# A change to a kernel

A Trainium2 kernel in raw Bass. Each change is traced through the code before it is run; then its result is given, and at the end why.

## The inputs

From the reference program:

~~~python
kernel_name = 'mk_macaron_d2_jaxref_r8_a1fea6'
~~~

The reference program's inputs, by name, type and shape:

~~~text
L0_attn_x: float32 [2, 1024, 128]
L0_attn_Wq: float32 [128, 128]
L0_attn_bq: float32 [128]
L0_attn_Wk: float32 [128, 128]
L0_attn_bk: float32 [128]
L0_attn_Wv: float32 [128, 1024]
L0_attn_bv: float32 [1024]
L0_attn_gamma: float32 [128]
L0_attn_beta: float32 [128]
L0_ffn_W_r: float32 [128, 128]
L0_ffn_W_k: float32 [128, 128]
L0_ffn_W_v: float32 [128, 128]
L0_ffn_mu_r: float32 [128]
L0_ffn_mu_k: float32 [128]
L1_attn_Wq: float32 [128, 128]
L1_attn_Wk: float32 [128, 128]
L1_attn_Wv: float32 [128, 128]
L1_attn_Wbeta: float32 [8, 128]
L1_attn_bbeta: float32 [8]
L1_attn_Walpha: float32 [8, 128]
L1_attn_balpha: float32 [8]
L1_attn_Wo: float32 [128, 128]
L1_attn_bo: float32 [128]
L1_ffn_Wr: float32 [128, 16]
L1_ffn_br: float32 [16]
L1_ffn_W1: float32 [16, 128, 128]
L1_ffn_b1: float32 [16, 128]
L1_ffn_g1: float32 [16, 128]
L1_ffn_be1: float32 [16, 128]
L1_ffn_W2: float32 [16, 128, 128]
L1_ffn_b2: float32 [16, 128]
~~~

## The kernel

This version passes the check below. Parts that the changes do not touch are left out, as marked.

~~~python
from contextlib import ExitStack
import concourse.bass as bass
from concourse import mybir
F32 = mybir.dt.float32
BF16 = mybir.dt.bfloat16
I32 = mybir.dt.int32
ACT = mybir.ActivationFunctionType
ALU = mybir.AluOpType
AX = mybir.AxisListType
P = 128
B, S = 2, 1024
NT = B * S // P
# ... lines 13 to 40 left out
def build(nc, A):
    with ExitStack() as ctx:
# ... lines 43 to 75 left out
        ps = ctx.enter_context(nc.psum_tensor("ps", [P, 8, 512], F32))
# ... lines 77 to 132 left out
        class Steps:
# ... lines 134 to 146 left out
            def finish(self, chain):
                while not self.advance(chain):
                    pass
# ... lines 150 to 154 left out
        class Chain:
            def __init__(self, steps):
                self.steps, self.last = steps, 0
# ... lines 158 to 174 left out
        def rsqrt(vs, out, v, n, at=12, ti=0):
# ... lines 176 to 185 left out
        def norm_vector_stats(dve, vs, n, half, double, apply=True):
# ... lines 187 to 221 left out
        def norm_tensor(pe, n, half, groups=(0, 1)):
            pe.wait_ge(n.xl_v, n.applied[half] + 1)
            pe.wait_ge(n.xl_a, n.applied[half] + 1)
            for g in groups:
# ... lines 226 to 230 left out
        def raw_tensor(pe, i, b, ready, groups=(0, 1)):
            for g in groups:
# ... lines 233 to 238 left out
        def raw_scalar(act, i, b, groups=(0, 1)):
            for g in groups:
# ... lines 241 to 339 left out
        def ffn_vector_add(dve, vs, f, half, quads=(0, 1)):
# ... lines 341 to 401 left out
        for o in range(NO):
            for k in range(32):
                ring.append(("mp", o, k))
                if k == TURN_AFTER and o > BY_PRODUCT:
                    ring.append(("turn", o - 1, 0))
        ring.append(("turn", NO - 1, 0))
        turn_at = {o: i for i, (kind, o, k) in enumerate(ring) if kind == "turn"}
# ... lines 409 to 428 left out
        def att_tensor_qk(pe, half, i, groups=(0, 1)):
# ... lines 430 to 434 left out
            for g in groups:
                ins = pe.matmul(ps[:, (0 if half else 2 * i) + g, :], wc(("att_q", "att_k")[i]),
                                xt[:, half, PAD + 512 * g:PAD + 512 * (g + 1)], start=True, stop=True)
            if 1 in groups:
# ... lines 439 to 456 left out
        def att_tensor_select(pe, i):
            h, first, parts, at, _ = select_of(i)
# ... lines 459 to 465 left out
            for c in range(3):
                one, two = parts[2 * c], parts[2 * c + 1]
                out = ps[32 * c:32 * c + 32, SELECT_BANKS[i % 2], :]
                if one == two:
                    ins = pe.matmul(out, a_sel[:, h, 16:48], a_parts[:, first + one, at:at + 512], start=True, stop=True)
                else:
                    pe.matmul(out, a_sel[:, h, 32:64], a_parts[:, first + one, at:at + 512], start=True, stop=False)
                    ins = pe.matmul(out, a_sel[:, h, 0:32], a_parts[:, first + two, at:at + 512], start=False, stop=True)
# ... lines 474 to 520 left out
        def att_sync_back(sp, b, i, quad, first=0):
# ... lines 522 to 525 left out
            for part, n in runs:
                sp.dma_start(dst[at:at + DK * n, b, hs, first:],
                             scratch[b, i, hs, part:part + n].rearrange("h k d s -> (k d) h s")[:, :, first:])\
                    .then_inc(a.stack[2 * b + quad], 16)
                at += DK * n
        def att_sync_negmax_rows(sp, first, last):
            for o in range(first, last):
# ... lines 533 to 558 left out
        def att_tensor(pe, between, ahead, summed):
# ... lines 560 to 621 left out
            for step in range(NSC // 4):
                o, i = step // 8, step % 8
                for h4 in range(4):
# ... lines 625 to 634 left out
                    between(pe, 4 * step + h4)
            values(NSC // 4 - 1)
            summed(pe)
            turn_out(NO - 1)
        def att_vector(dve, vs, between, in_last_octet, copied):
# ... lines 640 to 646 left out
            def ring_units(upto):
                while done.ring < upto:
# ... lines 649 to 669 left out
                    between(dve, u)
# ... lines 671 to 700 left out
        def att_scalar(act, between):
            for i in range(2):
                act.wait_ge(a.stored[i], 48)
            for n in range(NSC):
                o, step = n // 32, n // 4
                between(act, n)
# ... lines 707 to 720 left out
            between(act, NSC)
# ... lines 722 to 744 left out
        NTL = 2 * S // P + NE - 1
        NGR = (NTL + 3) // 4
        LEAD = 3
# ... lines 748 to 771 left out
        t_xg = arena_f(0, B, NGR, 4, P)
# ... lines 773 to 784 left out
        class Moe:
# ... lines 786 to 791 left out
            gs, gsel = sem("e_scales_summed"), sem("e_scales_in")
            rows_sent = [sem(f"e_rows_sent{b}") for b in range(B)]
            added = sem("e_x_added")
            def __init__(self, i, b, n, banks):
# ... lines 796 to 798 left out
                self.turn = i // B + 1
                self.all_sent = 16 * 2 * TB * (i // B + 1)
        class t:
            xg = [sem(f"t_rows_loaded{g}") for g in range(NGR)]
            xt, xtc = sem("t_rows_turned"), sem("t_rows_in")
            h, sq, sqr = sem("t_hidden"), sem("t_squared"), sem("t_squares_summed")
            z, zt, ac = sem("t_normed"), sem("t_normed_turned"), sem("t_gelu")
# ... lines 806 to 808 left out
        def tiles_in(g):
            return min(4, NTL - 4 * (g % NGR))
        def moe_tensor_logits(pe, m, groups=(0, 1), js=(0, 1, 2, 3)):
            b = m.b
            for g in groups:
# ... lines 814 to 906 left out
            nc.scalar.activation(d, d, ACT.Tanh, scale=0.5).then_inc(m.gap, 1)
        def moe_scalar_scales(act, m):
            act.wait_ge(m.gs, m.i + 1)
            nc.scalar.activation(r_sel[m.b].rearrange("p a b -> p (a b)"), ps[:, m.logit_bank, 256:320], ACT.Copy)\
                .then_inc(m.gsel, 1)
        def moe_pool_send(pool, m):
            n, b = m.n, m.b
            pool.wait_ge(n.xl_a, n.applied[b] + 1)
            pool.wait_ge(n.xl_v, n.applied[b] + 1)
            pool.wait_ge(m.slot, m.i + 1)
            pool.wait_ge(s_clean, 32 * B)
            for k in range(2):
                for j in range(TB):
                    pool.indirect_dma_start(
                        out=rows_in[b], out_offset=bass.IndirectOffsetOnAxis(ap=r_slot[b][:, k * TB + j:k * TB + j + 1], axis=0),
                        in_=xl[:, TB * b + j, :], in_offset=None).then_inc(m.sent, 16)
                if k == 0:
                    moe_pool_bias(pool, m)
        def moe_pool_bias(pool, m):
            pool.wait_ge(m.tix, m.i + 1)
            pool.wait_ge(s_b1row, 32)
            if m.i:
                pool.wait_ge(Moe.rows_got[1 - m.b], 48 * ((m.i - 1) // B + 1))
            pool.indirect_dma_start(out=r_bias[0:32].rearrange("p w i f -> p (w i f)"), out_offset=None,
                                    in_=bias_parts.rearrange("e w i f -> e (w i f)"),
                                    in_offset=bass.IndirectOffsetOnAxis(ap=r_tix[m.b][0:32], axis=0)).then_inc(m.bias, 16)
        def moe_pool_fetch(pool, m):
            b, i = m.b, m.i
            for k in range(4):
                pool.wait_ge(t.ys[k], 16 * 2 * (i + 1))
            for q in range(4):
                if i:
                    pool.wait_ge(t.yg[q], 64 * i)
                for j in (2 * q, 2 * q + 1):
                    for k in range(2):
                        pool.indirect_dma_start(
                            out=t_yg[:, b, k, j, :], out_offset=None, in_=rows_out[b],
                            in_offset=bass.IndirectOffsetOnAxis(ap=r_slot[b][:, k * TB + j:k * TB + j + 1], axis=0))\
                            .then_inc(t.yg[q], 16)
        def moe_sync_load(sp, m, g):
            b, u = m.b, NGR * m.i + g
            if g == 0:
                sp.wait_ge(m.sent, m.all_sent)
            if u >= NGR:
                sp.wait_ge(t.xt, u - NGR + 1)
            k = tiles_in(g)
            sp.dma_start(t_xg[:, b, g, 0:k, :],
                         rows_in[b].rearrange("(j p) c -> p j c", p=P)[:, 4 * g:4 * g + k, :]).then_inc(t.xg[g], 16)
        def moe_sync_bias(sp, m):
            sp.wait_ge(m.bias, 16 * m.turn)
            for i in range(3):
                sp.dma_start(brow[8 * i:8 * i + 8, m.b, :, :, :], r_bias[0:32, :, i, :]).then_inc(m.brow, 16)
        def moe_scalar_store(act, m, g):
            b, u = m.b, NGR * m.i + g
            act.wait_ge(t.yc, u + 1)
            k = tiles_in(g)
            act.dma_start(rows_out[b].rearrange("(j p) c -> p j c", p=P)[:, 4 * g:4 * g + k, :],
                          t_y[:, u % 4, 0:k, :]).then_inc(t.ys[u % 4], 16)
        def moe_sync(sp, pair):
            for m in pair:
# ... lines 967 to 973 stand in the diff
            def turn_in(u):
                m, g = pair[(u - u0) // NGR], (u - u0) % NGR
                pe.wait_ge(t.xg[g], 16 * (m.i + 1))
                if u >= u0 + 2:
                    pe.wait_ge(t.xtc, u - 1)
                for j in range(tiles_in(g)):
                    ins = pe.transpose(ps[:, TURN_IN_BANKS[u % 2], j * P:(j + 1) * P], t_xg[:, m.b, g, j, :], cc("ident"))
                ins.then_inc(t.xt, 1)
            def hidden(u):
                m, g = pair[(u - u0) // NGR], (u - u0) % NGR
                k = tiles_in(g)
                if g == 0:
                    pe.wait_ge(m.tab, m.i + 1)
                    pe.wait_ge(m.brow, 48 * m.turn)
                regs = [pe.alloc_register(f"e{u}_{j}") for j in range(4)]
                pe.load(regs, r_tab[m.b][0:1, 4 * g:4 * g + 4])
                at = [pe.snap(r, min_val=0, max_val=(NE - 1) * P) for r in regs]
                where[u] = regs, at
                pe.wait_ge(t.xtc, u + 1)
                if u >= u0 + 4:
                    pe.wait_ge(t.z, u - 3)
                bank = HIDDEN_BANKS[u % 4]
                pe.matmul(ps[:, bank, :], pick[:, g, :], brow[:, m.b, :, 0, :], start=True, stop=False)
                for j in range(k):
                    ins = pe.matmul(ps[:, bank, j * P:(j + 1) * P], t_xt[:, u % 2, j * P:(j + 1) * P],
                                    w1[:, :, :].rearrange("c e f -> c (e f)")[:, bass.ds(at[j], P)], start=False, stop=(j == k - 1))
                ins.then_inc(t.h, 1)
            def turn(u):
                g = (u - u0) % NGR
                pe.wait_ge(t.z, u + 1)
                for j in range(tiles_in(g)):
                    ins = pe.transpose(ps[:, turn_bank(last - u), j * P:(j + 1) * P], t_z[:, u % 4, j, :], cc("ident"))
                ins.then_inc(t.zt, 1)
            def out(u):
                m, g = pair[(u - u0) // NGR], (u - u0) % NGR
                k = tiles_in(g)
                pe.wait_ge(t.ac, u + 1)
                bank = out_bank(last - u)
                if u == last - 1:
                    pe.wait_ge(t.yc, u - 1)
                elif u >= u0 + 1 and u != last - 2:
                    pe.wait_ge(t.yc, u)
                regs, at = where.pop(u)
                pe.matmul(ps[:, bank, :], pick[:, g, :], brow[:, m.b, :, 1, :], start=True, stop=False)
                for j in range(k):
                    ins = pe.matmul(ps[:, bank, j * P:(j + 1) * P], t_a[:, u % 2, j * P:(j + 1) * P],
                                    w2[:, :, :].rearrange("c e f -> c (e f)")[:, bass.ds(at[j], P)], start=False, stop=(j == k - 1))
                ins.then_inc(t.y, 1)
                for r in regs:
                    pe.free_register(r)
            def routed(m):
                pe.wait_ge(m.slot, m.i + 1)
                pe.wait_ge(m.pick, m.i + 1)
                pe.wait_ge(m.gsel, m.i + 1)
            routed(pair[0])
            turn_in(u0)
            for u in range(u0, u0 + LEAD):
# ... lines 1031 to 1038 stand in the diff
                hidden(u + LEAD)
                out(u)
            turn(last - 3)
            turn(last - 2)
            out(last - 3)
            turn(last - 1)
            out(last - 2)
            out(last - 1)
        def turn_bank(left):
# ... lines 1048 to 1054 stand in the diff
                k = tiles_in(u)
                act.wait_ge(t.xt, u + 1)
                if u >= u0 + 2:
                    act.wait_ge(t.h, u - 1)
                nc.scalar.activation(t_xt[:, u % 2, 0:P * k], ps[:, TURN_IN_BANKS[u % 2], 0:P * k], ACT.Copy).then_inc(t.xtc, 1)
            def squares(u):
                k = tiles_in(u)
                act.wait_ge(t.h, u + 1)
                if u >= u0 + 2:
                    act.wait_ge(t.sqr, u - 1)
                nc.scalar.activation(t_sq[:, u % 2, 0:k, :], ps[:, HIDDEN_BANKS[u % 4], 0:P * k].rearrange("p (j f) -> p j f", f=P),
                                     ACT.Square).then_inc(t.sq, 1)
            def gelu(u):
                m, g = pair[(u - u0) // NGR], (u - u0) % NGR
                act.wait_ge(t.zt, u + 1)
                if u >= u0 + 2:
                    act.wait_ge(t.y, u - 1)
                for j in range(tiles_in(g)):
                    k = 4 * g + j
                    ins = nc.scalar.activation(t_a[:, u % 2, j * P:(j + 1) * P], ps[:, turn_bank(last - u), j * P:(j + 1) * P], ACT.Gelu,
                                               bias=r_sel[m.b][:, 1, k:k + 1], scale=r_sel[m.b][:, 0, k:k + 1])
                ins.then_inc(t.ac, 1)
            def out_in(u):
                k = tiles_in(u)
                act.wait_ge(t.y, u + 1)
                if u >= 4:
                    act.wait_ge(t.ys[u % 4], 16 * (u // 4))
                nc.scalar.activation(t_y[:, u % 4, 0:k, :], ps[:, out_bank(last - u), 0:P * k].rearrange("p (j f) -> p j f", f=P), ACT.Copy)\
                    .then_inc(t.yc, 1)
            for u in range(u0, u0 + LEAD + 1):
                rows(u)
                if u < u0 + LEAD:
                    squares(u)
# ... lines 1088 to 1096 stand in the diff
                squares(u + LEAD)
                out_in(u)
            gelu(last - 3)
            store(last - 4)
            gelu(last - 2)
            out_in(last - 3)
            gelu(last - 1)
            store(last - 3)
            out_in(last - 2)
# ... lines 1106 to 1112 stand in the diff
                dve.wait_ge(t.sq, u + 1)
                at, pos = place(u)
                nc.vector.tensor_reduce(t_ss[:, at, pos:pos + k], t_sq[:, u % 2, 0:k, :], AX.X, ALU.add).then_inc(t.sqr, 1)
            def place(u):
                return (u + 1) // 2 % 2, 4 * ((u + 1) % 2)
            def rstds(first, last):
                at, pos = place(first)
                k = 4 * (last - first) + tiles_in(last)
                v = t_ss[:, at, pos:pos + k]
                yield vs.mark(nc.vector.tensor_scalar(v, v, 1.0 / P, EPS, ALU.mult, ALU.add))
                yield from rsqrt(vs, t_rs[:, at, pos:pos + k], v, k, at=16, ti=1)
            def scaled(u):
                k = tiles_in(u)
                at, pos = place(u)
                if u >= u0 + 4:
                    dve.wait_ge(t.zt, u - 3)
                nc.vector.tensor_tensor(
                    t_z[:, u % 4, 0:k, :], ps[:, HIDDEN_BANKS[u % 4], 0:P * k].rearrange("p (j f) -> p j f", f=P),
# ... lines 1131 to 1143 stand in the diff
            dve.wait_ge(m.gate, m.i + 1)
            for q in range(4):
                dve.wait_ge(t.yg[q], 64 * (m.i + 1))
                for j in (2 * q, 2 * q + 1):
                    xq = x[:, TB * b + j, :]
                    ins = nc.vector.scalar_tensor_tensor(out=xq, in0=t_yg[:, b, 0, j, :], scalar=r_e[b][:, 0, j:j + 1], in1=xq,
                                                         op0=ALU.mult, op1=ALU.add)
                vs.step(ins)
                for j in (2 * q, 2 * q + 1):
                    xq = x[:, TB * b + j, :]
                    ins = nc.vector.scalar_tensor_tensor(out=xq, in0=t_yg[:, b, 1, j, :], scalar=r_e[b][:, 1, j:j + 1], in1=xq,
                                                         op0=ALU.mult, op1=ALU.add)
                ins.then_inc(m.added, 1)
            dve.wait_ge(m.added, 4 * (m.i + 1))
        NG = 2 * NH
        l_qm = [arena_f(0, 4, S), arena_f(8192, 4, S)]
        l_k = [arena_f(4096, TB, P), arena_f(24576, TB, P)]
        l_kt = [arena_f(5120, S), arena_f(25600, S)]
        l_qt = [arena_f(6144, S), arena_f(26624, S)]
        l_te = [arena_f(7168, TB, P), arena_f(12288, TB, P)]
        l_ot = [arena_f(14336, TB, P), arena_f(13312, TB, P)]
        l_dqt = [arena_f(4096, S), arena_f(24576, S)]
        l_vp = arena_f(20480, NT, NH, 2 * DK)
        l_as = [arena_f(17408, NH, P), arena_f(18432, NH, P)]
        l_gate = [route_f(0, TB, NG), arena_f(27648, TB, NG)]
        l_ln = [route_f(128, TB, NH), arena_f(27776, TB, NH)]
        l_dk = [route_f(192, TB, NH), arena_f(27840, TB, NH)]
        l_tot = [route_f(256, TB, NH), arena_f(27904, TB, NH)]
        l_dq = [route_f(320, TB, NH), arena_f(27968, TB, NH)]
        l_r2 = small[:, 23, 0:NT]
        l_et = small[:, 22, 0:NT]
        l_rope = arena_f(28032, 2, 2 * S)
        l_s = xl
        l_wp = [wvs, bvs]
        FRONT = {"turn": 0, "ab": 2, "k": 3, "cum": 7, "q": 8, "kt": 12, "v": 14, "kv": 16, "dqt": 18}
        FRONT_BANKS = [(4, 5, 6, 7), (6, 7)]
        class l:
            tables = sem("l_rope_tables")
            sums, centred, swapped = sem("l_weight_sums"), sem("l_weights_centred"), sem("l_weights_swapped")
            tp, xt = sem("l_x_turned"), sem("l_x_in")
            ab, ab_in, gate = sem("l_gate_products"), sem("l_gates_scaled"), sem("l_gates")
            sig, bet, ln = sem("l_sigmoids"), sem("l_beta"), sem("l_ln_beta")
            cum, dec, dqs, dqr = sem("l_sums"), sem("l_decays"), sem("l_query_decay"), sem("l_query_decay_spread")
            kp, kr, kd = sem("l_k_products"), sem("l_k_times_table"), sem("l_k_roped")
            qp, qr, qd, qm = sem("l_q_products"), sem("l_q_times_table"), sem("l_q_roped"), sem("l_q_by_head")
            kt, ktc = sem("l_k_turned"), sem("l_k_in")
            vps, vp, clear = sem("l_v_products"), sem("l_values_spread"), sem("l_values_cleared")
            dqt, dqtc = sem("l_query_decay_turned"), sem("l_query_decay_in")
            kv, te, s = sem("l_kv"), sem("l_kv_in"), sem("l_states")
            sc, as_ = sem("l_scores"), sem("l_scores_masked")
            o, oc = sem("l_out"), sem("l_out_in")
            done, y = sem("l_projected"), sem("l_x_added")
        def front_bank(b, kind, i):
            banks = FRONT_BANKS[b]
            return banks[(FRONT[kind] + i) % len(banks)]
        def front_in(b, step):
            kind = max((k for k in FRONT if FRONT[k] <= step), key=lambda k: FRONT[k])
            i = step - FRONT[kind]
            return {"turn": (l.xt, 2 * b + i + 1), "ab": (l.ab_in, b + 1), "k": (l.kr, 4 * b + i + 1), "cum": (l.dec, 3 * b + 3),
                    "q": (l.qr, 4 * b + i + 1), "kt": (l.ktc, 2 * b + i + 1), "v": (l.vp, 4 * b + 2 * i + 2),
# ... lines 1204 to 1220 left out
        def lin_pool_swap(pool):
            pool.wait_ge(l.centred, 2)
            for name, dst in zip(("q", "k"), l_wp):
                src = lin_weight(name).rearrange("p (i two) -> p i two", two=2)
                out = dst[:, :].rearrange("p (i two) -> p i two", two=2)
# ... lines 1226 to 1228 left out
        class LinTensor:
# ... lines 1230 to 1239 left out
            def turn(self, g):
                bank = self.bank("turn", g)
                self.pe.wait_ge(self.m.added, 4 * self.m.i + 2 * g + 2)
                for j in range(4):
                    ins = self.pe.transpose(ps[:, bank, j * P:(j + 1) * P], x[:, TB * self.b + 4 * g + j, :], cc("ident"))
                ins.then_inc(l.tp, 1)
# ... lines 1246 to 1282 left out
            def kv(self, g):
                bank = self.bank("kv", g)
                self.pe.wait_ge(l.vp, 4 * self.b + 2 * g + 2)
                for j in range(4):
                    t = 4 * g + j
                    v = l_vp[:, TB * self.b + t, :, :].rearrange("p (i two) (a d) -> p i (two a) d", two=2, a=2)[:, :, 0::3, :]
# ... lines 1289 to 1331 left out
        def lin_tensor(pe, m, routing, last):
            l0, l1 = LinTensor(pe, 0, m[0]), LinTensor(pe, 1, m[1])
            l0.turn(0)
            l0.turn(1)
# ... lines 1336 to 1354 left out
            l1.turn(0)
            l1.turn(1)
# ... lines 1357 to 1399 left out
        class LinScalar:
            def __init__(self, act, b):
                self.act, self.b = act, b
            def x_in(self, g):
                self.act.wait_ge(l.tp, 2 * self.b + g + 1)
                nc.scalar.activation(xt[:, self.b, PAD + 512 * g:PAD + 512 * (g + 1)], ps[:, front_bank(self.b, "turn", g), :],
# ... lines 1406 to 1449 left out
        class LinVector:
# ... lines 1451 to 1498 left out
            def v(self, g):
# ... lines 1500 to 1504 left out
                src = ps[:, front_bank(b, "v", g), :].rearrange("p (t i two d) -> p t i two d", t=4, two=2, d=DK)
                dst = l_vp[:, ts, :, :].rearrange("p t (i two) d -> p t i two d", two=2)
                scale = l_dk[b][:, 4 * g:4 * g + 4, :].rearrange("p t (i two) -> p t i two", two=2)
# ... lines 1508 to 1540 left out
            def out_in(self, half):
                g = 2 * self.b + half
                self.dve.wait_ge(l.o, 4 * g + 4)
                self.dve.wait_ge(l.dqtc, g + 1)
                nc.vector.tensor_tensor(l_ot[self.b][:, 4 * half:4 * half + 4, :].rearrange("p a b -> p (a b)"), ps[:, 4 + g % 2, :],
                                        l_dqt[self.b][:, 512 * half:512 * (half + 1)], ALU.mult).then_inc(l.oc, 1)
# ... lines 1547 to 1551 left out
        def lin_vector(dve, vs, m, n, after, m5):
# ... lines 1553 to 1564 left out
            vs.finish(Chain(l0.states()))
# ... lines 1566 to 1568 left out
            norms = Chain(norm_vector_stats(dve, vs, n, 1, False, False))
# ... lines 1570 to 1575 left out
            vs.finish(norms)
# ... lines 1577 to 1580 left out
            l0.out_in(0)
# ... lines 1582 to 1591 left out
            l0.out_in(1)
# ... lines 1593 to 1596 left out
            norms = Chain(norm_vector_stats(dve, vs, after, 0, False))
            for _ in range(4):
                vs.advance(norms)
            vs.finish_both(Chain(l1.states()), norms)
            l1.mask(0)
            l1.mask(1)
            vs.finish(Chain(moe_vector_gap(dve, vs, m5[0])))
            l1.mask(2)
            l1.mask(3)
            vs.finish(Chain(moe_vector_slots(dve, vs, m5[0])))
            l1.mask(4)
            l1.out_in(0)
# ... lines 1609 to 1612 left out
            l1.out_in(1)
            dve.wait_ge(l.y, 3)
            norms = Chain(norm_vector_stats(dve, vs, after, 1, False))
# ... lines 1616 to 1621 left out
            vs.finish(Chain(moe_vector_gap(dve, vs, m5[1])))
            vs.finish(norms)
            vs.finish(Chain(moe_vector_slots(dve, vs, m5[1])))
# ... lines 1625 to 1632 left out
        m3 = [Moe(b, b, n3, ((4, 1), (6, 7))[b]) for b in range(B)]
        m5 = [Moe(2 + b, b, n5, (6, 7)) for b in range(B)]
        block = ctx.enter_context(nc.Block())
        @block.sync
        def _(sp):
# ... lines 1638 to 1642 left out
            sp.dma_start(row[:, :], A["rows"].to_broadcast([P, RTOTAL])).then_inc(s_w, 16)
# ... lines 1644 to 1679 left out
            moe_sync(sp, m3)
            sp.dma_start(l_vp.rearrange("p t h d -> p (t h d)").rearrange("p (a b) -> p a b", b=256),
                         bc(zerof[:, :].unsqueeze(1), [P, 16, 256])).then_inc(l.clear, 16)
            moe_sync(sp, m5)
# ... lines 1684 to 1700 left out
        def _(pool):
# ... lines 1702 to 1723 left out
            moe_pool_send(pool, m3[0])
            moe_pool_send(pool, m3[1])
            moe_pool_fetch(pool, m3[0])
            moe_pool_fetch(pool, m3[1])
            moe_pool_send(pool, m5[0])
            moe_pool_send(pool, m5[1])
            moe_pool_fetch(pool, m5[0])
            moe_pool_fetch(pool, m5[1])
# ... lines 1732 to 1744 left out
        def tensor_in_attention(pe, n):
# ... lines 1746 to 1757 left out
            if 252 <= n < 256:
                pe.wait_ge(a.done, NO - 1)
                moe_tensor_logits(pe, m3[0], ((n - 252) // 2,), HALVES[n % 2])
# ... lines 1761 to 1775 left out
        def vector_between(vs):
            stats = Chain(norm_vector_stats(nc.vector, vs, n2, 0, False))
            first = ring_upto(32 * 4 + 12)
            def between(dve, u):
# ... lines 1780 to 1787 left out
                if first <= u:
                    vs.advance(stats)
                if u == len(ring) - 1:
                    vs.finish(stats)
            return between
        def vector_in_last_octet(dve, vs, add):
# ... lines 1794 to 1798 left out
            vs.finish(Chain(norm_vector_stats(dve, vs, n3, 0, False)))
            vs.finish(Chain(moe_vector_gap(dve, vs, m3[0])))
# ... lines 1801 to 1818 left out
        def _(dve):
            vs = Steps(dve, s_v)
            dve.wait_ge(s_x[0], 32)
            vs.finish(Chain(norm_vector_stats(dve, vs, n0, 0, False)))
            dve.wait_ge(s_x[1], 32)
            norms = Chain(norm_vector_stats(dve, vs, n0, 1, False))
            for _ in range(8):
                vs.advance(norms)
            dve.wait_ge(s_set, 4)
            dve.wait_ge(s_w, 48)
            norm_vector_xt(dve, n0, 0)
            for _ in range(4):
                vs.advance(norms)
            ffn_vector_mix(dve, vs, n0, f0, 0)
            lin_vector_centre(dve)
            vs.finish(norms)
            dve.wait_ge(s_wv, 16)
            nc.vector.tensor_reduce(wvs[:, :], arena_f(28672, P, 8), AX.X, ALU.add).then_inc(s_wvs, 1)
            nc.vector.tensor_reduce(bvs[:, :], rc("bv").rearrange("p (a b) -> p a b", b=8), AX.X, ALU.add)\
                .then_inc(s_wvs, 1)
            ffn_vector_add(dve, vs, f0, 0)
            norm_vector_xt(dve, n0, 1)
            ffn_vector_mix(dve, vs, n0, f0, 1)
            vs.finish(Chain(norm_vector_stats(dve, vs, n1, 0, True)))
            ffn_vector_add(dve, vs, f0, 1, (0,))
            dve.wait_ge(s_get, 1)
            nc.vector.tensor_copy(ge[:, :, :], ps[0:NE, 1, 0:2 * P].rearrange("p (a b) -> p a b", a=2)).then_inc(s_ge, 1)
            norm_vector_xt(dve, n1, 0, permuted=True, affine=True)
            ffn_vector_add(dve, vs, f0, 1, (1,))
            norms = Chain(norm_vector_stats(dve, vs, n1, 1, True))
            for _ in range(10):
                vs.advance(norms)
            att_vector_rest(dve, 0, 0)
            for _ in range(5):
                vs.advance(norms)
            att_vector_rest(dve, 0, 1)
            att_vector_part3(dve, 0, 0)
            for _ in range(3):
                vs.advance(norms)
            att_vector_part3(dve, 0, 1)
            dve.wait_ge(s_wvs, 2)
            att_vector_values(dve, 0)
            vs.finish(norms)
            slots = Chain(moe_vector_slots(dve, vs, m3[0]))
            def behind_last_values():
                dve.wait_ge(s_set, 8)
                for _ in range(5):
                    vs.advance(slots)
            att_vector(dve, vs, vector_between(vs), vector_in_last_octet, behind_last_values)
            dve.wait_ge(a.stored[3], 48)
            vs.finish(Chain(norm_vector_stats(dve, vs, n2, 1, False)))
            for _ in range(4):
                vs.advance(slots)
            norm_vector_xt(dve, n2, 1)
            ffn_vector_mix(dve, vs, n2, f2, 1)
            vs.finish(slots)
            ffn_vector_add(dve, vs, f2, 1)
            norms = Chain(norm_vector_stats(dve, vs, n3, 1, False))
            for _ in range(STATS_DONE):
                vs.advance(norms)
            vs.finish(Chain(moe_vector_gap(dve, vs, m3[1])))
            vs.finish(norms)
            vs.finish(Chain(moe_vector_slots(dve, vs, m3[1])))
# ... lines 1882 to 1892 stand in the diff
            norm_scalar_apply(act, n0, 0)
            act.wait_ge(s_w, 48)
            norm_scalar_xt(act, n0, 0)
            ffn_scalar_k(act, f0, 0)
            ffn_scalar_r(act, f0, 0)
            norm_scalar_apply(act, n0, 1)
            norm_scalar_xt(act, n0, 1)
            ffn_scalar_k(act, f0, 1)
            ffn_scalar_r(act, f0, 1)
            norm_scalar_apply(act, n1, 0)
            norm_scalar_xt(act, n1, 0, permuted=True, affine=True)
            for i in range(2):
                att_scalar_part1(act, i)
            for i in range(2):
                att_scalar_part2(act, 0, i)
            for i in range(3):
                att_scalar_select(act, i)
            norm_scalar_apply(act, n1, 1)
            for i in range(3, 6):
                att_scalar_select(act, i)
            norm_scalar_xt(act, n1, 1, permuted=True, affine=True)
            for i in range(6, 9):
                att_scalar_select(act, i)
            att_scalar_f32(act, 0)
            for i in range(9, NSEL):
                att_scalar_select(act, i)
            att_scalar_f32(act, 1)
            att_scalar(act, scalar_in_attention)
            act.wait_ge(a.stored[3], 48)
            moe_scalar_gate(act, m3[0])
            norm_scalar_apply(act, n2, 1)
            norm_scalar_xt(act, n2, 1)
            ffn_scalar_k(act, f2, 1)
            ffn_scalar_r(act, f2, 1)
            raw_scalar(act, 1, 1)
# ... lines 1928 to 1934 stand in the diff
            moe_scalar_gate(act, m5[0])
            moe_scalar_scales(act, m5[0])
# ... lines 1937 to 1943 stand in the diff
            keep_clock(pe, 0, CLOCK_FILL)
            pe.wait_ge(s_w, 48)
            pe.wait_ge(s_set, 4)
            norm_tensor(pe, n0, 0)
            lin_tensor_sums(pe)
            keep_clock(pe, 0, 3)
            ffn_tensor_k(pe, f0, 0)
            ffn_tensor_r(pe, f0, 0)
            pe.wait_ge(l.centred, 2)
            ffn_tensor_v(pe, f0, 0)
            norm_tensor(pe, n0, 1)
            ffn_tensor_k(pe, f0, 1)
            ffn_tensor_r(pe, f0, 1)
            ffn_tensor_v(pe, f0, 1)
            pe.wait_ge(f0.relu, 4)
            for i, name in enumerate(("g1", "be1")):
                ins = pe.transpose(ps[0:NE, 1, i * P:(i + 1) * P], wc(name), cc("ident"))
            ins.then_inc(s_get, 1)
            norm_tensor(pe, n1, 0)
            pe.wait_ge(s_ge, 1)
            att_tensor_project(pe, n1, 0)
            for i in range(3):
                att_tensor_select(pe, i)
            pe.wait_ge(a.onesv, 2)
            att_tensor(pe, tensor_in_attention, tensor_in_first_octet, lambda pe: moe_tensor_count(pe, m3[0]))
            keep_clock(pe, FILL_BANK, 12)
            norm_tensor(pe, n2, 1)
            keep_clock(pe, FILL_BANK, 3)
            ffn_tensor_k(pe, f2, 1)
            moe_tensor_turn_bases(pe, m3[0])
            ffn_tensor_r(pe, f2, 1)
            ffn_tensor_v(pe, f2, 1)
            raw_tensor(pe, 1, 1, lambda g: pe.wait_ge(f2.added, 2 * B + g + 3), (0,))
            keep_clock(pe, FILL_BANK, 1)
            raw_tensor(pe, 1, 1, lambda g: pe.wait_ge(f2.added, 2 * B + g + 3), (1,))
            moe_tensor_logits(pe, m3[1])
            moe_tensor_scales(pe, m3[0])
            keep_clock(pe, FILL_BANK, 8)
            moe_tensor_count(pe, m3[1])
            keep_clock(pe, FILL_BANK, 7)
            def between_m3(k):
                if k == 0:
# ... lines 1986 to 1992 stand in the diff
                pe.wait_ge(l.dqtc, 2 * B - 1 + g)
            def routing_m5(k):
                if k == 1:
                    raw_tensor(pe, 2, 0, turned_before)
                if k == 2:
                    moe_tensor_logits(pe, m5[0])
                if k == 5:
                    moe_tensor_count(pe, m5[0])
                if k == 8:
                    moe_tensor_turn_bases(pe, m5[0])
                if k == 10:
                    moe_tensor_scales(pe, m5[0])
            def routed_before(g):
                pe.wait_ge(l.y, 3 + g)
                pe.wait_ge(m5[0].pick if g else m5[0].gsel, m5[0].i + 1)
            def behind_last_chunk(g):
                if g:
                    moe_tensor_logits(pe, m5[1], (0,))
                raw_tensor(pe, 3, 1, routed_before, (g,))
                if g:
                    moe_tensor_logits(pe, m5[1], (1,))
                else:
                    keep_clock(pe, 0, 2)
            lin_tensor(pe, m3, routing_m5, behind_last_chunk)
            keep_clock(pe, FILL_BANK, 13)
            moe_tensor_count(pe, m5[1])
            def between_m5(k):
                if k == 0:
# ... lines 2021 to 2027 stand in the diff
        a, n = CCOLS[name]
        c[:, a:a + n] = v
    i = np.arange(P)
    put("ident", np.eye(P))
    put("causal", (i[:, None] <= i[None, :]))
    put("blocks", (i[:, None] // DK == i[None, :] // DK))
    half = DK // 2
    inv = (np.float32(1.0) / np.power(np.float32(10000.0), np.arange(half, dtype=np.float32) / np.float32(half)))
    ang = np.arange(S, dtype=np.float32)[:, None] * inv.astype(np.float32)[None, :]
    cos, sin = np.cos(ang).astype(np.float32), np.sin(ang).astype(np.float32)
    table = np.stack([np.repeat(cos, 2, axis=1), np.stack([-sin, sin], axis=2).reshape(S, DK)], axis=1)
    table = np.tile(table, (1, 1, NH))
    c[:, CTOTAL:CTOTAL + 2 * S] = table.reshape(TB, P, 2 * P).transpose(1, 0, 2).reshape(P, 2 * S)
    c[:, CTOTAL + 2 * S:] = table.transpose(2, 1, 0).reshape(P, 2 * S)
    put("rank", NE - np.arange(NE)[None, :])
    put("quarter", (i[:, None] // DK) % 4 == np.arange(4)[None, :])
    put("ones", 1.0)
    put("head", i[:, None] // DK == np.arange(NH)[None, :])
    put("tiles", P * np.arange(32)[None, :])
    put("tile", P * i[:, None])
    put("pick", i[:, None] % 8 == np.arange(8)[None, :])
    return c
def kernel(**inputs):
    import numpy as _np
    import concourse.bacc as _bacc
    from concourse.bass_utils import run_bass_kernel_spmd as _run
    g = {k: _np.ascontiguousarray(v) for k, v in inputs.items()}
    col = lambda v: v.reshape(P, 1)
    rowv = lambda v: v.reshape(1, -1)
    wpack = _np.concatenate([
        g["L0_ffn_W_r"].T, g["L0_ffn_W_k"].T, g["L0_ffn_W_v"].T, g["L0_attn_Wq"], g["L0_attn_Wk"],
        g["L1_attn_Wq"].T, g["L1_attn_Wk"].T, g["L1_attn_Wv"].T, g["L1_attn_Walpha"].T, g["L1_attn_Wbeta"].T,
        g["L1_attn_Wo"].T, g["L1_ffn_Wr"], col(g["L0_ffn_mu_r"]), col(g["L0_ffn_mu_k"]), col(g["L0_attn_gamma"]),
        col(g["L0_attn_beta"]), col(g["L0_attn_bq"]), col(g["L0_attn_bk"]), g["L1_ffn_g1"].T, g["L1_ffn_be1"].T], axis=1)
    rows = _np.concatenate([rowv(g["L0_attn_bv"]), rowv(g["L1_attn_bo"]), rowv(g["L1_attn_balpha"]),
                            rowv(g["L1_attn_bbeta"]), rowv(g["L1_ffn_br"])], axis=1)
    arrays = {
        "x": g["L0_attn_x"].reshape(B * S, P), "wpack": _np.ascontiguousarray(wpack), "consts": shape_constants(_np),
        "rows": _np.ascontiguousarray(rows), "wv": g["L0_attn_Wv"], "w1": g["L1_ffn_W1"], "w2": g["L1_ffn_W2"],
        "b1": g["L1_ffn_b1"], "b2": g["L1_ffn_b2"]}
    nc = _bacc.Bacc("TRN2", target_bir_lowering=False, num_devices=1)
    A = {k: nc.dram_tensor(f"in_{k}", v.shape, F32, kind="ExternalInput").ap() for k, v in arrays.items()}
    A["out"] = nc.dram_tensor("out_x", (B * S, P), F32, kind="ExternalOutput").ap()
    build(nc, A)
    r = _run(nc, [{f"in_{k}": v for k, v in arrays.items()}], core_ids=[0])
    return r.results[0]["out_x"].reshape(B, S, P)
~~~

## The check

Each version is built for the chip and then run in the instruction-level simulator with its race detector on. The run must end, and the outputs must be finite and agree with the reference within bounds. A version can fail by a data race, a semaphore race, a deadlock, NaN or inf, wrong values, a read of memory that it has not written, or a refusal by the build. The simulator fills memory that was never written with NaN and refuses most reads of bytes that still belong to an earlier tile.

## Change 1, to the kernel above

~~~diff
--- before.py
+++ after.py
@@ -967,7 +967,7 @@
                 moe_sync_bias(sp, m)
                 for g in range(NGR):
                     moe_sync_load(sp, m, g)
-        def moe_tensor(pe, pair, between):
+        def moe_tensor(pe, pair, between, apart):
             u0 = NGR * pair[0].i
             last = u0 + 2 * NGR
             where = {}
@@ -1031,8 +1031,23 @@
                 turn_in(u + 1)
                 hidden(u)
                 between(u - u0)
+            first = u0
+            if apart:
+                for u in range(u0, u0 + NGR):
+                    turn(u)
+                    if u + LEAD + 1 < u0 + NGR:
+                        turn_in(u + LEAD + 1)
+                    if u + LEAD < u0 + NGR:
+                        hidden(u + LEAD)
+                    out(u)
+                first = u0 + NGR
             routed(pair[1])
-            for u in range(u0, last - LEAD):
+            if apart:
+                turn_in(first)
+                for u in range(first, first + LEAD):
+                    turn_in(u + 1)
+                    hidden(u)
+            for u in range(first, last - LEAD):
                 turn(u)
                 if u + LEAD + 1 < last:
                     turn_in(u + LEAD + 1)
@@ -1048,7 +1063,7 @@
             return TURN_IN_BANKS[0] if left == 2 else TURN_BANK
         def out_bank(left):
             return TURN_IN_BANKS[1] if left == 2 else OUT_BANK
-        def moe_scalar(act, pair, between):
+        def moe_scalar(act, pair, between, apart):
             u0 = NGR * pair[0].i
             last = u0 + 2 * NGR
             def rows(u):
@@ -1088,9 +1103,26 @@
             between()
             def store(u):
                 moe_scalar_store(act, pair[(u - u0) // NGR], (u - u0) % NGR)
-            for u in range(u0, last - LEAD):
+            first = u0
+            if apart:
+                first = u0 + NGR
+                for u in range(u0, first):
+                    gelu(u)
+                    if u > u0:
+                        store(u - 1)
+                    if u + LEAD + 1 < first:
+                        rows(u + LEAD + 1)
+                    if u + LEAD < first:
+                        squares(u + LEAD)
+                    out_in(u)
+                store(first - 1)
+                for u in range(first, first + LEAD + 1):
+                    rows(u)
+                    if u < first + LEAD:
+                        squares(u)
+            for u in range(first, last - LEAD):
                 gelu(u)
-                if u > u0:
+                if u > first or u > u0 and not apart:
                     store(u - 1)
                 if u + LEAD + 1 < last:
                     rows(u + LEAD + 1)
@@ -1106,7 +1138,7 @@
             store(last - 2)
             out_in(last - 1)
             store(last - 1)
-        def moe_vector_tiles(dve, vs, pair, behind):
+        def moe_vector_tiles(dve, vs, pair, behind, apart):
             u0 = NGR * pair[0].i
             def summed(u):
                 k = tiles_in(u)
@@ -1131,13 +1163,14 @@
                     bc(t_rs[:, at, pos:pos + k].unsqueeze(2), [P, k, P]), ALU.mult).then_inc(t.z, 1)
             last = u0 + 2 * NGR - 1
             for u in range(u0 - 1, last + 1, 2):
-                groups = range(max(u, u0), min(u + 1, last) + 1)
-                for v in groups:
-                    summed(v)
-                dve.wait_ge(t.sqr, groups[-1] + 1)
-                vs.finish(Chain(rstds(groups[0], groups[-1])))
-                for v in groups:
-                    scaled(v)
+                two = range(max(u, u0), min(u + 1, last) + 1)
+                for groups in [[v] for v in two] if apart and u + 1 == u0 + NGR else [two]:
+                    for v in groups:
+                        summed(v)
+                    dve.wait_ge(t.sqr, groups[-1] + 1)
+                    vs.finish(Chain(rstds(groups[0], groups[-1])))
+                    for v in groups:
+                        scaled(v)
             behind()
         def moe_vector_add(dve, vs, m):
             b = m.b
@@ -1882,11 +1915,11 @@
             def behind_m3():
                 moe_vector_add(dve, vs, m3[0])
                 vs.finish(Chain(norm_vector_stats(dve, vs, n4, 0, False, False)))
-            moe_vector_tiles(dve, vs, m3, behind_m3)
+            moe_vector_tiles(dve, vs, m3, behind_m3, False)
             lin_vector(dve, vs, m3, n4, n5, m5)
             def behind_m5():
                 moe_vector_add(dve, vs, m5[0])
-            moe_vector_tiles(dve, vs, m5, behind_m5)
+            moe_vector_tiles(dve, vs, m5, behind_m5, True)
             moe_vector_add(dve, vs, m5[1])
         @block.scalar
         def _(act):
@@ -1928,7 +1961,7 @@
             norm_scalar_apply(act, n3, 1)
             moe_scalar_scales(act, m3[0])
             moe_scalar_gate(act, m3[1])
-            moe_scalar(act, m3, lambda: moe_scalar_scales(act, m3[1]))
+            moe_scalar(act, m3, lambda: moe_scalar_scales(act, m3[1]), False)
             lin_scalar(act)
             raw_scalar(act, 2, 0)
             norm_scalar_apply(act, n5, 0)
@@ -1937,7 +1970,7 @@
             raw_scalar(act, 3, 1)
             norm_scalar_apply(act, n5, 1)
             moe_scalar_gate(act, m5[1])
-            moe_scalar(act, m5, lambda: moe_scalar_scales(act, m5[1]))
+            moe_scalar(act, m5, lambda: moe_scalar_scales(act, m5[1]), True)
         @block.tensor
         def _(pe):
             pe.wait_ge(s_set, 2)
@@ -1986,7 +2019,7 @@
                     moe_tensor_turn_bases(pe, m3[1])
                 if k == 2:
                     moe_tensor_scales(pe, m3[1])
-            moe_tensor(pe, m3, between_m3)
+            moe_tensor(pe, m3, between_m3, False)
             pe.wait_ge(t.yc, 2 * NGR)
             def turned_before(g):
                 pe.wait_ge(l.y, 2)
@@ -2021,7 +2054,7 @@
                     moe_tensor_turn_bases(pe, m5[1])
                 if k == 2:
                     moe_tensor_scales(pe, m5[1])
-            moe_tensor(pe, m5, between_m5)
+            moe_tensor(pe, m5, between_m5, True)
 def shape_constants(np):
     c = np.zeros((P, CTOTAL + 4 * S), np.float32)
     def put(name, v):
~~~

### Trace

1. Hunks in order.
- `moe_tensor` gains `apart`. For `apart`, `turn`/`turn_in`/`hidden`/`out` of the first batch run before `routed(pair[1])`, then the second batch has its own lead-in. Touches the turn-in, hidden, turn and out banks, `t_xt`, `t_z`, `t_a`, and semaphores `t.xt`, `t.h`, `t.zt`, `t.y`.
- `moe_scalar`: the same split, with `store(first - 1)` between the halves and a changed `store` condition.
- `moe_vector_tiles`: the pair straddling the batches is split into two singles (`t_ss`, `t_rs`, `t.sqr`, `t.z`).
- Call sites: m3 passes False, m5 passes True.

2. Sizes. `moe_pool_fetch` waits for `16 * 2 * (i + 1)` on each of four `t.ys`, so a batch has eight groups. `pick` has eight columns and `brow` takes 8 rows per part, which agrees. So NGR = 8. For m5, `pair[0].i` = 2, u0 = 16, the middle is 24, and PE `last` = 32. With False every branch reduces to the old code: `first` = u0, and the store condition becomes `u > u0`.

3. PE order for m5: `turn_in` 16..19 with `hidden` 16..18 and `between` 0..2. Then u = 16..23 runs `turn(u)`, `turn_in(u+4)` up to 23, `hidden(u+3)` up to 23, `out(u)`. Then `routed(pair[1])`, `turn_in` 24..27, `hidden` 24..26, then u = 24..28, and the tail for 29..31. Each group gets each step once.

4. ACT order: `rows` 16..19, `squares` 16..18, `between()`, then u = 16..23, `store(23)`, `rows` 24..27 and `squares` 24..26, then u = 24..28. At u = 24 the condition `u > first or u > u0 and not apart` is false, so 23 is not stored twice. Stores 24..27 come at u = 25..28 and the tail stores 28..31. `t.ys` therefore reaches 96 per slot after group 23, which the fetch of m5[0] needs.

5. DVE: `range(15, 32, 2)` gives [16], [17,18], ..., [23,24], ..., [31]. u = 23 meets `u + 1 == u0 + NGR`, giving [23] and [24]. `place(23)` is (0, 0) and `place(24)` is (0, 4), disjoint columns. `rstds(23, 23)` has k = 3 (31 tiles in all), all written by `summed(23)`. `rstds(24, 24)` has k = 4. No unwritten column is read.

6. Does the seam deadlock? `turn(23)` needs `t.z` 24, hence `squares(23)`, issued by ACT at u = 20 after `hidden(23)`. DVE [23] no longer needs group 24, so z reaches 24. Without the split, `summed(24)` would block it. Then `turn_in(24)` needs xtc 23, `turn_in(25)` xtc 24, both met by `rows(23)`. `rows(24)` needs xt 25 and h 23. `hidden(24)` needs xtc 25 and z 21. `squares(26)` needs sqr 25, from `summed(24)`, which needs sq 25 from `squares(24)`. `turn(24)` needs z 25 from [24]. `out(24)` needs yc 24 from `out_in(23)`. At u = 28, `turn_in` stops and `hidden(31)` needs z 28. No cycle.

7. Loads: `moe_sync_load` for u = 24 waits `t.xt` 17, met by `turn_in(16)`. `t.xg[g]` goes from 48 to 64 only after `turn_in(16+g)`, which waited on 48. No two increments can stand in for each other there.

8. Registers: `hidden` takes four, `out` frees four. At most four groups are outstanding, as before, and names `e{u}_{j}` stay unique.

9. Slot reuse: `t_a` by `t.y` u-1, `t_z` by `t.zt` u-3, `t_y` by `t.ys`, `t_xt` by `t.h` u-1, `t_sq` by `t.sqr` u-1. `turn(24)` overwrites TURN_BANK after `out(23)` waited for ac 24, so `gelu(23)` has finished reading. These close.

10. What did the moved `routed(pair[1])` guard? It waits slot, pick and `pe.wait_ge(m.gsel, m.i + 1)`. `gsel` is raised by `moe_scalar_scales`, an ACT read of `ps[:, m.logit_bank, 256:320]` into `r_sel`. PE itself never reads `r_sel` in the printed lines. One effect of the wait is therefore that PE did not write that PSUM bank before ACT had emptied it. Previously it preceded `turn(16)`, `hidden(19)` and `out(16)`. Now all of them come before it.

11. Is there another order? PE raises the scales through `between_m5(2)` (`moe_tensor_scales(pe, m5[1])`), then goes straight to `turn(16)`, which waits only `pe.wait_ge(t.z, u + 1)`, z 17. z 17 comes from `scaled(16)`, which rests on `squares(16)`. On ACT that precedes `between()`, where m5[1]'s scales are read. So z 17 does not imply that the read is done. `hidden(19)` waits xtc 20 from `rows(19)`, also before `between()`. Only `out(16)` waits on `t.ac` 17, from `gelu(16)`, after the read.

12. Which bank? `m5 = Moe(..., (6, 7))`, so the scales of m5[1] sit in 6 or 7. The constants TURN_IN_BANKS, HIDDEN_BANKS, TURN_BANK, OUT_BANK and the unpacking of `banks` are left out. The scales are live while `turn_in` 16..19 and `hidden` 16..18 run, so in the passing code their bank can be none of those five. With four hidden banks, two turn-in banks, one turn and one out, the logit bank is the fourth hidden, the turn or the out bank, if all eight are distinct. The fourth hidden bank would be met by `hidden(19)`, the turn bank by `turn(16)`. Only the out bank is still ordered.

13. Overlap in the turn-bank case: `turn(16)` writes columns 0..511 as four 128-column transposes, and j = 2 covers 256..383, including 256..319. The Trainium skill says of PSUM that any two engines on one bank and quadrant at once collide, and that the hardware does not arbitrate. Even disjoint columns would count.

14. Does `gelu(24)` still find `r_sel` for m5[1]? The ACT write is ordered by gsel, then `routed(pair[1])`, then `turn(24)` and zt 25. That closes. `hidden(24)` waits `m.tab` and `m.brow` for m5[1] itself, which closes too.

15. Weighing: the loops, counts and seam hold with no deadlock. The exposed place is the ACT read of m5[1]'s scales against PE's `turn(16)` or `hidden(19)`, whose only former order was the gsel wait now placed after the first batch. It is safe only if the logit bank is the out bank, which the printed lines do not settle. Two of the three possible placements race, so the forecast is a data race in PSUM, with real doubt left by the hidden bank constants.

Verdict before the run: it fails with a data race (chance of passing: 36 in 100).

### Result

The version failed with a data race.

~~~text
PsumBankConflict: PSUM bank conflict (core 0): PE WRITE(ps) and the earlier Activation READ(ps) both use PSUM bank 6, partitions 0-31, and nothing orders them: the earlier instruction is Activation instruction #549 and engine PE is only synchronized with Activation instructions through #546.
Prior Instruction I-4754 : ACT Activation wait:S[e_scales_summed]>=4 out=[dt.float32@route_set+1612:[[1712, 128], [1, 64]]] in=[dt.float32@ps_set+3328:[[4096, 128], [1, 64]], 0, 1, 0] func=ActivationFunctionType.Copy  update:S[e_scales_in]++1
Current Instruction I-8493 :  PE Matmult wait:S[t_normed]>=17 out=[dt.float32@ps_set+3072:[[4096, 128], [1, 128]]] in=[dt.float32@cst_set:[[581, 128], [1, 128]], dt.float32@arena_set+15360:[[32128, 128], [1, 128]]] start_tensor_calc=True stop_tensor_calc=True is_transpose=True tile_size=(128, 128) tile_position=(0, 0) 
~~~

## Trying a fix

Steps 11 and 13 found it: bank 6 is TURN_BANK and m5[1]'s logit bank. PE's `turn(16)`, waiting `t_normed` 17, writes +3072; Activation #549 (`e_scales_summed` 4) reads +3328, and PE knows Activation only through #546. `routed(pair[1])` must precede the first batch.

~~~diff
--- before.py
+++ after.py
@@ -1032,4 +1032,5 @@
                 hidden(u)
                 between(u - u0)
+            routed(pair[1])
             first = u0
             if apart:
@@ -1042,5 +1043,4 @@
                     out(u)
                 first = u0 + NGR
-            routed(pair[1])
             if apart:
                 turn_in(first)
~~~

PE again waits gsel 4 before `turn(16)`, so the scales read is over. ACT reaches that read after `rows(19)` and `squares(18)`, which need only the lead-in and `between_m5(2)`, so no cycle forms. Slot and pick waits return to their passing position too. The batches stay apart on all three engines. The remaining risk is a second fault at the seam, in left-out parts such as `rsqrt`; the printed waits there close. Chance of passing: 88 in 100.

The patched version passed the check.

The run confirms that `routed(pair[1])` before the first batch cures the race without a deadlock; nothing was run on a chip. The `gsel` wait alone closes this pair, so "must" is too wide: the slot and pick waits are back unproven as needed, and the first batch may not overtake them. The forecast's "need only the lead-in and `between_m5(2)`" is false: `squares(18)` also waits for `t.sqr` 17 from DVE.

## Why change 1 failed

The rule is that any two engines on one PSUM bank and quadrant need an order, even at disjoint columns. In the kernel before the change `routed(pair[1])` stood before the loop, and its `pe.wait_ge(m.gsel, m.i + 1)` held PE until ACT had emptied the scales.

A chip could be harmed too: the Trainium skill's page on PSUM says that such accesses at the same time collide without arbitration, with wrong read data and status 1004. The third transpose of `turn(16)`, columns 256 to 383, could also overwrite the scales before they are read (not run).

The trace in hindsight. The forecast was right, by the real cause. Steps 10 and 11 decided it: the gsel wait moved, and z 17 does not imply that the scales were read.

Step 12 is false in "The scales are live while `turn_in` 16..19 and `hidden` 16..18 run". `moe_tensor_scales` is called in `between_m5(2)`, which PE issues after `turn_in(19)` and `hidden(18)`.

Step 12 also rested on left-out bank constants and on the guess that all eight banks are distinct. The result settles them this far: the logit bank is 6 and `turn(16)` writes it, the turn-bank case. The report on disjoint columns bears out step 13. Step 5's "31 tiles in all" rests on `NE`, which is not printed. The patched version's pass agrees with step 6, which found no deadlock at the seam.

To carry over. When a grouped wait is moved later past a batch of PE work, check every PSUM bank that the wait kept PE from writing, at whatever columns, while another engine read or wrote it, and not only the operands that PE reads itself. The wait may move where another wait already gives that order.
